# Separate tail for the last feed-forward group: down projection, rounding, residual and store in finer pieces

A Trainium2 kernel in raw Bass, reviewed for correctness before it was run.

## The reference

~~~python
import numpy as np
import jax
import jax.numpy as jnp
def _softmax(x, axis=-1):
    return jax.nn.softmax(x, axis=axis)
def _gelu(x):
    return jax.nn.gelu(x, approximate=True)
def _silu(x):
    return jax.nn.silu(x)
def _sigmoid(x):
    return jax.nn.sigmoid(x)
def _layernorm(x, axis=-1, eps=1e-05):
    m = jnp.mean(x, axis=axis, keepdims=True)
    v = jnp.var(x, axis=axis, keepdims=True)
    return (x - m) / jnp.sqrt(v + eps)
def _scatter_add(tgt, idx, src, axis=0):
    return tgt.at[idx].add(src)
def _segment_sum(src, seg, n):
    return jax.ops.segment_sum(src, seg, n)
kernel_name = 'mk_xattn_ffn_d1_seqx_r8_b8fdf1'
def setup_inputs(seed: int=0):
    np.random.seed(seed)
    _w = jnp.asarray
    def _rec_inputs():
        import jax
        import jax.numpy as jnp
        _rk = jax.random.key(seed)
        x = -0.0002928 + 1 * jax.random.normal(jax.random.fold_in(_rk, 1), (64, 64, 128), jnp.float32)
        _lenS = 64 - jax.random.randint(jax.random.fold_in(_rk, 7), (64,), 0, max(1, 64 // 4) + 1, jnp.int32)
        _lenS2 = 64 - jax.random.randint(jax.random.fold_in(_rk, 8), (64,), 0, max(1, 64 // 4) + 1, jnp.int32)
        _ctx_1024P = jax.random.normal(jax.random.fold_in(_rk, 11), (64, 16, 128), jnp.float32)
        _ctx_1024c = jax.random.dirichlet(jax.random.fold_in(_rk, 511), 0.3 * jnp.ones((16,), jnp.float32), (64, 64))
        _ctx_1024t = jnp.einsum('bsk,bkd->bsd', _ctx_1024c, _ctx_1024P)
        _ctx_1024t = _ctx_1024t * jax.lax.rsqrt(jnp.mean(jnp.square(_ctx_1024t)) + 1e-12) * 0.953939
        ctx_1024 = -1.39393e-06 + 0.999914 * (_ctx_1024t + 0.3 * jax.random.normal(jax.random.fold_in(_rk, 611), (64, 64, 128), jnp.float32))
        return (x, ctx_1024)
    x, ctx_1024 = _rec_inputs()
    def _L0_xattn_setup():
        import jax, jax.numpy as jnp
        import numpy as np
        DIM = 128
        H = 16
        DH = DIM // H
        EPS = 1.1920928955078125e-07
        def _rms_norm(t, gamma):
            var = jnp.mean(jnp.square(t), axis=-1, keepdims=True)
            return t * jax.lax.rsqrt(var + EPS) * gamma
        key = jax.random.key(seed)
        ks = jax.random.split(key, 6)
        b, n, m = (2, 256, 256)
        x = jax.random.normal(ks[0], (b, n, DIM), dtype=jnp.float32)
        c = jax.random.normal(ks[1], (b, m, DIM), dtype=jnp.float32)
        Wq = jax.random.normal(ks[2], (DIM, DIM), dtype=jnp.float32) * 0.02
        bq = jnp.zeros((DIM,), dtype=jnp.float32)
        Wkv = jax.random.normal(ks[3], (2 * DIM, DIM), dtype=jnp.float32) * 0.02
        bkv = jnp.zeros((2 * DIM,), dtype=jnp.float32)
        q_gamma = jnp.ones((DH,), dtype=jnp.float32)
        k_gamma = jnp.ones((DH,), dtype=jnp.float32)
        return {'x': x, 'c': c, 'Wq': Wq, 'bq': bq, 'Wkv': Wkv, 'bkv': bkv, 'q_gamma': q_gamma, 'k_gamma': k_gamma}
    _L0_xattn_all = _L0_xattn_setup()
    _L0_xattn_in = {k: v for k, v in _L0_xattn_all.items() if k in ('Wq', 'bq', 'Wkv', 'bkv', 'q_gamma', 'k_gamma')}
    del _L0_xattn_all
    def _L0_ffn_setup():
        import jax, jax.numpy as jnp
        import numpy as np
        MANT_BITS = 8
        _PWL_X = jnp.linspace(-4.0, 4.0, 33, dtype=jnp.float32)
        _PWL_Y = 0.5 * _PWL_X * (1.0 + jax.lax.erf(_PWL_X / jnp.sqrt(jnp.float32(2.0))))
        def float2fix(x, mantissa_bits):
            s = jnp.float32(2.0 ** mantissa_bits)
            q = jnp.round(x * s) / s
            return x + jax.lax.stop_gradient(q - x)
        def pwlin_gelu_basic(x, mantissa_bits_in, mantissa_bits_out):
            xq = float2fix(x, mantissa_bits_in)
            y = jnp.interp(xq, _PWL_X, _PWL_Y)
            y = jnp.where(xq > 4.0, xq, jnp.where(xq < -4.0, jnp.float32(0.0), y))
            return float2fix(y, mantissa_bits_out)
        key = jax.random.key(seed)
        k_x, k_w1, k_b1, k_w2, k_b2 = jax.random.split(key, 5)
        dim, ff_dim = (128, 512)
        B, S = (32, 64)
        sc1 = 1.0 / np.sqrt(dim)
        sc2 = 1.0 / np.sqrt(ff_dim)
        return {'x': jax.random.normal(k_x, (B, S, dim), dtype=jnp.float32), 'w1': jax.random.uniform(k_w1, (dim, ff_dim), jnp.float32, -sc1, sc1), 'b1': jax.random.uniform(k_b1, (ff_dim,), jnp.float32, -sc1, sc1), 'w2': jax.random.uniform(k_w2, (ff_dim, dim), jnp.float32, -sc2, sc2), 'b2': jax.random.uniform(k_b2, (dim,), jnp.float32, -sc2, sc2)}
    _L0_ffn_all = _L0_ffn_setup()
    _L0_ffn_in = {k: v for k, v in _L0_ffn_all.items() if k in ('w1', 'b1', 'w2', 'b2')}
    del _L0_ffn_all
    return {'x': x, 'ctx_1024': ctx_1024, 'L0_xattn_Wq': _L0_xattn_in['Wq'], 'L0_xattn_bq': _L0_xattn_in['bq'], 'L0_xattn_Wkv': _L0_xattn_in['Wkv'], 'L0_xattn_bkv': _L0_xattn_in['bkv'], 'L0_xattn_q_gamma': _L0_xattn_in['q_gamma'], 'L0_xattn_k_gamma': _L0_xattn_in['k_gamma'], 'L0_ffn_w1': _L0_ffn_in['w1'], 'L0_ffn_b1': _L0_ffn_in['b1'], 'L0_ffn_w2': _L0_ffn_in['w2'], 'L0_ffn_b2': _L0_ffn_in['b2']}
def reference(x, ctx_1024, L0_xattn_Wq, L0_xattn_bq, L0_xattn_Wkv, L0_xattn_bkv, L0_xattn_q_gamma, L0_xattn_k_gamma, L0_ffn_w1, L0_ffn_b1, L0_ffn_w2, L0_ffn_b2):
    import jax
    import jax.numpy as jnp
    def _L0_xattn_ref(x, c, Wq, bq, Wkv, bkv, q_gamma, k_gamma):
        import jax, jax.numpy as jnp
        import numpy as np
        DIM = 128
        H = 16
        DH = DIM // H
        EPS = 1.1920928955078125e-07
        def _rms_norm(t, gamma):
            var = jnp.mean(jnp.square(t), axis=-1, keepdims=True)
            return t * jax.lax.rsqrt(var + EPS) * gamma
        b, n, _ = x.shape
        m = c.shape[1]
        q = x @ Wq.T + bq
        q = q.reshape(b, n, H, DH).transpose(0, 2, 1, 3)
        kv = c @ Wkv.T + bkv
        kv = kv.reshape(b, m, H, DH, 2).transpose(0, 2, 1, 3, 4)
        k = kv[..., 0]
        v = kv[..., 1]
        q = _rms_norm(q, q_gamma)
        k = _rms_norm(k, k_gamma)
        scale = 1.0 / jnp.sqrt(jnp.asarray(DH, dtype=q.dtype))
        scores = jnp.einsum('bhnd,bhmd->bhnm', q, k) * scale
        attn = jax.nn.softmax(scores, axis=-1)
        out = jnp.einsum('bhnm,bhmd->bhnd', attn, v)
        out = out.transpose(0, 2, 1, 3).reshape(b, n, H * DH)
        return out
    def _L0_ffn_ref(x, w1, b1, w2, b2):
        import jax, jax.numpy as jnp
        import numpy as np
        MANT_BITS = 8
        _PWL_X = jnp.linspace(-4.0, 4.0, 33, dtype=jnp.float32)
        _PWL_Y = 0.5 * _PWL_X * (1.0 + jax.lax.erf(_PWL_X / jnp.sqrt(jnp.float32(2.0))))
        def float2fix(x, mantissa_bits):
            s = jnp.float32(2.0 ** mantissa_bits)
            q = jnp.round(x * s) / s
            return x + jax.lax.stop_gradient(q - x)
        def pwlin_gelu_basic(x, mantissa_bits_in, mantissa_bits_out):
            xq = float2fix(x, mantissa_bits_in)
            y = jnp.interp(xq, _PWL_X, _PWL_Y)
            y = jnp.where(xq > 4.0, xq, jnp.where(xq < -4.0, jnp.float32(0.0), y))
            return float2fix(y, mantissa_bits_out)
        h = jnp.einsum('bsd,df->bsf', x, w1) + b1
        h = float2fix(h, MANT_BITS)
        h = pwlin_gelu_basic(h, MANT_BITS, MANT_BITS)
        h = float2fix(h, MANT_BITS)
        out = jnp.einsum('bsf,fd->bsd', h, w2) + b2
        return float2fix(out, MANT_BITS)
    x = x + _L0_xattn_ref(_layernorm(x, axis=-1), ctx_1024, L0_xattn_Wq, L0_xattn_bq, L0_xattn_Wkv, L0_xattn_bkv, L0_xattn_q_gamma, L0_xattn_k_gamma)
    x = x + _L0_ffn_ref(_layernorm(x, axis=-1), L0_ffn_w1, L0_ffn_b1, L0_ffn_w2, L0_ffn_b2)
    return x
_drawn_inputs = setup_inputs
def setup_inputs(seed=0):
    import zlib
    import numpy as np
    out = dict(_drawn_inputs(seed))
    spreads = {'L0_xattn_bq': (0.0, 0.387),
     'L0_xattn_bkv': (0.0, 0.1),
     'L0_xattn_q_gamma': (1.0, 0.6),
     'L0_xattn_k_gamma': (1.0, 0.6)}
    factors = {'L0_ffn_b1': 3.306}
    for name, (base, spread) in spreads.items():
        noise = np.random.default_rng([zlib.crc32(name.encode()), seed]).standard_normal(out[name].shape)
        drawn = base * np.exp(spread * noise) if base else spread * noise
        out[name] = jnp.asarray(drawn.astype(out[name].dtype))
    for name, factor in factors.items():
        out[name] = (out[name] * factor).astype(out[name].dtype)
    return out
~~~

## The kernel before

This version passed the check below.

Parts that the change does not touch are left out, as marked.

~~~python
from contextlib import ExitStack
import numpy as np
import concourse.bass as bass
from concourse import mybir
F32 = mybir.dt.float32
F16 = mybir.dt.float16
I32 = mybir.dt.int32
ALU = mybir.AluOpType
ACT = mybir.ActivationFunctionType
AX = mybir.AxisListType
P = 128
BATCH, SEQ, DIM = 64, 64, 128
TOKENS = BATCH * SEQ
HEADS, DH = 16, 8
FF = 512
TILES = TOKENS // P
STEPS = TILES // 2
PAIRS = HEADS // 2
ROWS = 32
KT = HEADS * ROWS // P
SIDE = 2 * HEADS * ROWS
K_BASE = SIDE + ROWS
VW = 16
GT = 4
GROUPS = TILES // GT
GTOK = GT * P
CH = FF // P
UNITS = 2
UW = CH // UNITS * GTOK
SAFE_SCORE = 60.0
LOWEST_SHIFT = -60000.0
LN_EPS = 1e-5
RMS_EPS = 1.1920928955078125e-07
FIX = 256.0
ROUND = 12582912.0
SEG = 64
def xattn_ffn(nc, x_d, ctx_d, wq_d, bq_d, wkv_d, bkv_d, gq_d, gk_d, w1_d, b1_d, w2_d, b2_d, out_d):
# ... lines 38 to 45 left out
    with ctx:
        def sb(name, shape, dt=F32):
            return ctx.enter_context(nc.sbuf_tensor(name, shape, dt))
        def ps(name, shape, dt=F32):
            return ctx.enter_context(nc.psum_tensor(name, shape, dt))
# ... lines 51 to 114 left out
        bound_sq = sb("bound_sq", [P, 1])
        minus_max = sb("minus_max", [P, TILES * HEADS], F16)
        row_max = sb("row_max", [P, 4, KT])
        x_guard = sb("x_guard", [P, DIM])
        c_guard = sb("c_guard", [P, DIM])
        xn_guard = sb("xn_guard", [P, 1, DIM])
        x2T = [sb(f"x2T{k}", [P, GTOK]) for k in range(2)]
        hz = [sb(f"hz{u}", [P, UW]) for u in range(UNITS)]
        seg0 = [sb(f"seg0{u}", [P, UW]) for u in range(UNITS)]
        frac = [sb(f"frac{u}", [P, UW], I32) for u in range(UNITS)]
        g_lo = [sb(f"g_lo{k}", [P, UW]) for k in range(3)]
        y_raw = [sb(f"y_raw{u}", [P, UW]) for u in range(UNITS)]
        act_q = [sb(f"act_q{u}", [P, UW // GTOK, GTOK]) for u in range(UNITS)]
        bank_in = ps("bank_in", [P, 512])
        g_hi = ps("g_hi", [P, UW])
        bank_qk = g_hi[:, 0:512]
        bank_qkT = g_hi[:, 512:1024].bitcast(F16)
        bank_o = ps("bank_o", [P, 512])
        banks_s = [ps(f"banks_s{t}", [P, 1024]) for t in range(2)]
        def bank_s(i):
            return banks_s[i // 2][:, 512 * (i % 2):512 * (i % 2 + 1)]
        names = """wqkv_loaded small_loaded ffw_loaded identity_set identity_ready consts_set consts_ready
            b_zeroed v_zeroed parts_zeroed blocks_set w_transposed w_ready setup_dve gqk_ready bqk_ready ffn_ready
            x_loaded c_loaded c_free ln_stats ln_var ln_rstd xn_centred xn_ready
            in_t in_t_copied qk_proj qk_squared ms_ready ms_logged rms_ready qk_normed q_scaled
            hi_ready shift_ready lo_ready parts_t parts_t_copied0 parts_t_copied1 scores_ready probs_ready v_proj v_evac
            pv_done outT_copied out_back den_ready attn_ready x1_ready
            bound_sq_ready g_done g_loaded g_stats g_moments g_var g_rstd g_centred g_xn g_in_t g_in_copied
            g_qk g_squared g_ms g_logged g_rms g_normed g_scaled g_high g_parts_t g_parts_copied g_scores g_max
            ln2_stats ln2_var ln2_rstd xn2_ready x2_t x2_t_copied h_first hz_first h_proj hz_ready
            seg_ready frac_ready glo_ready ghi_ready rise_ready slope_done gelu0_done gelu1_done actq0_ready actq1_ready
            actq0_used ff_proj ffr_ready y_ready y_stored""".split()
        S = {n: ctx.enter_context(nc.semaphore(n)) for n in names}
        def wait(eng, name, value):
            if not isinstance(value, int) or value > 0:
                eng.wait_ge(S[name], value)
        def wait_alone(eng, name, value):
            wait(eng, name, value)
            if not isinstance(value, int):
                eng.nop(nofuse=True)
        block = ctx.enter_context(nc.Block())
        SAFE_BITS = int(np.float32((SAFE_SCORE / DH) ** 2).view(np.int32))
        def guarded(eng, tile_stages):
            eng.wait_ge(S["bound_sq_ready"], 1)
            bits = eng.value_load(bound_sq[0:1, 0:1].bitcast(I32))
            with eng.If(bits > SAFE_BITS):
                with eng.Fori(0, TILES) as t:
                    tile_stages(t)
                eng.wait_ge(S["g_done"], TILES + 1)
        def tok(step_or_group, tile, tiles_per):
            return bass.ds((step_or_group * tiles_per + tile) * P, P)
        LOOP_FROM, LOOP_TO = 2, STEPS - 4
        @block.sync
        def _(sp):
            def load_x(s):
                wait(sp, "x_loaded", s * 16)
                sp.dma_start(x_all[:, bass.ds(s * 2 * P, 2 * P)].rearrange("p (t d) -> p t d", t=2),
                             x_tok[:, bass.ds(s * 2, 2), :]).then_inc(S["x_loaded"], 16)
            def load_c(s, par):
                wait(sp, "c_loaded", s * 16)
                wait(sp, "c_free", s * 16 if not isinstance(s, int) or s > 1 else 0)
                sp.dma_start(c_in[par][:], c_tok[:, bass.ds(s * 2, 2), :]).then_inc(S["c_loaded"], 16)
            load_x(0)
            for gg in range(2):
                for half in range(2):
                    at = B_Q + 64 * gg + 32 * half
                    sp.dma_start(b_rows[:, at:at + 32].rearrange("p (i d) -> p i d", d=DH),
                                 bq_d[64 * gg:64 * gg + 64].rearrange("(i f d) -> f i d", f=2, d=DH)[half].unsqueeze(0).to_broadcast([3, 4, DH])).then_inc(S["small_loaded"], 16)
            for dst, src in (
                             (bkv_rep[:], bkv_d.unsqueeze(0).to_broadcast([P, 2 * DIM])),
                             (gq_rep[:], gq_d.unsqueeze(0).to_broadcast([P, DH])),
                             (gk_rep[:], gk_d.unsqueeze(0).to_broadcast([P, DH]))):
                sp.dma_start(dst, src).then_inc(S["small_loaded"], 16)
            load_c(0, 0)
            load_x(1)
            load_c(1, 1)
            load_x(2)
            load_x(3)
            for dst, src in ((w1[:], w1_d), (w2[:], w2_v),
                             (b_rows[:, B_1:B_2], b1_d.unsqueeze(0).to_broadcast([3, FF])),
                             (b_rows[:, B_2:B_END], b2_d.unsqueeze(0).to_broadcast([3, DIM]))):
                sp.dma_start(dst, src).then_inc(S["ffw_loaded"], 16)
            def guard(t):
                sp.wait_ge(S["g_done"], t + 1)
                sp.dma_start(x_guard[:], x_tok[:, t, :]).then_inc(S["g_loaded"], 16)
                sp.dma_start(c_guard[:], c_tok[:, t, :]).then_inc(S["g_loaded"], 16)
            guarded(sp, guard)
            with sp.Fori(1, STEPS // 2 - 1) as j:
                load_c(2 * j, 0)
                load_x(2 * j + 2)
                load_c(2 * j + 1, 1)
                load_x(2 * j + 3)
            load_c(STEPS - 2, 0)
            load_c(STEPS - 1, 1)
            with sp.Fori(0, GROUPS) as g:
                sp.wait_ge(S["y_ready"], g + 1)
                sp.dma_start(out_tok[:, bass.ds(g * GT, GT), :],
                             x_all[:, bass.ds(g * GTOK, GTOK)].rearrange("p (t d) -> p t d", t=GT)).then_inc(S["y_stored"], 16)
            sp.wait_ge(S["y_stored"], 16 * GROUPS)
        @block.gpsimd
        def _(pool):
            g = nc.gpsimd
            g.memset(ident[:], 0.0).then_inc(S["identity_set"], 1)
            pool.wait_ge(S["identity_set"], 1)
            g.affine_select(out=ident[:], in_=ident[:], compare_op=ALU.not_equal, fill=1.0, base=0,
                            pattern=[[-1, P]], channel_multiplier=1).then_inc(S["identity_ready"], 1)
            g.memset(ln_eps[:], LN_EPS).then_inc(S["consts_set"], 1)
            g.memset(minus_half[:], -0.5).then_inc(S["consts_set"], 1)
            pool.wait_ge(S["consts_set"], 2)
            def layer_norm(out, x, mean, spread, times, n, sems, count):
                var_done, rstd_done, centred, done = (S[name] for name in sems)
                g.tensor_scalar(var_eps[:, 0:n], spread, times, LN_EPS, ALU.mult, ALU.add).then_inc(var_done, 1)
                g.tensor_tensor(out, x.rearrange("p (t d) -> p t d", t=n), mean.to_broadcast([P, n, DIM]), ALU.subtract).then_inc(centred, 1)
                pool.wait_ge(var_done, count)
                g.tensor_tensor(rstd[:, 0:n], var_eps[:, 0:n], minus_half[:, 0:n], ALU.pow).then_inc(rstd_done, 1)
                pool.wait_ge(centred, count)
                pool.wait_ge(rstd_done, count)
                g.tensor_tensor(out, out, rstd[:, 0:n].unsqueeze(2).to_broadcast([P, n, DIM]), ALU.mult).then_inc(done, 1)
            def norm_x(s):
                wait(pool, "ln_stats", s + 1)
                wait_alone(pool, "in_t", s)
                layer_norm(xn[:], x_all[:, bass.ds(s * 2 * P, 2 * P)], stats[:, :, 1:2], stats[:, :, 2], 1.0 / DIM, 2,
                           ("ln_var", "ln_rstd", "xn_centred", "xn_ready"), s + 1)
            def rstd_x2(s):
                wait(pool, "ln2_stats", s + 1)
                wait_alone(pool, "xn2_ready", 2 * s)
                g.tensor_scalar(var_eps2[:], stats2[:, :, 2], 1.0 / DIM, LN_EPS, ALU.mult, ALU.add).then_inc(S["ln2_var"], 1)
                pool.wait_ge(S["ln2_var"], s + 1)
                g.tensor_tensor(rstd2[:], var_eps2[:], minus_half[:], ALU.pow).then_inc(S["ln2_rstd"], 1)
            def scale_q(s):
                wait(pool, "qk_normed", s + 1)
                q = qk_hat[:, 0, :, :].rearrange("p t (h d) -> p (t h) d", d=DH)
                g.tensor_tensor(q, q, gqk[:, :].unsqueeze(1).to_broadcast([P, 2 * HEADS, DH]),
                                ALU.mult).then_inc(S["q_scaled"], 1)
            def lows(s):
                wait(pool, "hi_ready", s + 1)
                wait(pool, "parts_t", 2 * s)
                g.tensor_tensor(low_slot, qk_hat[:].rearrange("p w t (h d) -> p w (t h) d", d=DH), high_slots[:, :, :, 0, :],
                                ALU.subtract).then_inc(S["lo_ready"], 1)
            def residual(s):
                wait(pool, "attn_ready", s + 1)
                xs = x_all[:, bass.ds(s * 2 * P, 2 * P)]
                g.tensor_tensor(xs, xs, attn[:], ALU.add).then_inc(S["x1_ready"], 1)
            def step(s):
                if runs(s + 2, STEPS):
# ... lines 260 to 270 left out
            g.memset(parts[:], 0.0).then_inc(S["parts_zeroed"], 1)
            pool.wait_ge(S["parts_zeroed"], 1)
            g.memset(slot(1, 3)[:, :, 0], 1.0).then_inc(S["parts_zeroed"], 1)
            pool.wait_ge(S["v_zeroed"], 2)
            for k in range(2):
                for half in range(2):
                    wait(pool, "blocks_set", 2 * k + half)
                    g.memset(v_blk[k][64 * half:64 * half + 64, :, :, half, DH:DH + 1].rearrange("p b q e -> p b (q e)"), 1.0).then_inc(S["blocks_set"], 1)
            pool.wait_ge(S["blocks_set"], 4)
            pool.wait_ge(S["gqk_ready"], 1)
            def guard(t):
                wait_alone(pool, "g_moments", t + 1)
                layer_norm(xn_guard[:], x_guard[:], moments[:, :, 0:1], moments[:, :, 1], 1.0, 1, ("g_var", "g_rstd", "g_centred", "g_xn"), t + 1)
            guarded(pool, guard)
            for s in range(-1, LOOP_FROM):
                step(s)
            with pool.Fori(LOOP_FROM // 2, LOOP_TO // 2) as j:
                step(2 * j)
                step(2 * j + 1)
            for s in range(LOOP_TO, STEPS - 1):
                step(s)
            def f_interpolate(gr, u):
                n = UNITS * gr + u
                wait(pool, "slope_done", n + 1)
                if gr + 1 < GROUPS:
                    wait(pool, "frac_ready", n + UNITS + 1)
                g.tensor_tensor(y_raw[u][:], g_lo[n % 3][:], y_raw[u][:], ALU.add).then_inc(S[f"gelu{u}_done"], 1)
            step(STEPS - 1)
            rstd_x2(STEPS - 2)
            residual(STEPS - 1)
            rstd_x2(STEPS - 1)
            for gr in range(GROUPS - 1):
                f_interpolate(gr, 0)
                f_interpolate(gr, 1)
            f_interpolate(GROUPS - 1, 0)
        @block.scalar
        def _(act):
            a = nc.scalar
            for dst, src in ((wq_raw[:], wq_d), (wkv_raw[:], wkv_v)):
                act.dma_start(dst, src).then_inc(S["wqkv_loaded"], 16)
            a.preload_act_table_set("natural_log_exp_and_others")
            def copy_in(s):
                wait(act, "in_t", s + 1)
                wait(act, "v_proj", s)
                a.activation(xcT[:].rearrange("p a t n -> p (a t n)"), bank_in[:], ACT.Copy).then_inc(S["in_t_copied"], 1)
            def square(s):
                wait(act, "qk_proj", s + 1)
                wait(act, "ms_ready", s)
                a.activation(qk_sq[:].rearrange("p t q d -> p (t q d)"), bank_qk, ACT.Square).then_inc(S["qk_squared"], 1)
            def rms(s):
                wait(act, "ms_ready", s + 1)
                a.activation(ms_ln[:], ms[:], ACT.Ln, bias=rms_eps[:], scale=1.0 / DH).then_inc(S["ms_logged"], 1)
                wait(act, "ms_logged", s + 1)
                wait(act, "qk_normed", s)
# ... lines 325 to 352 left out
            def guard(t):
# ... lines 354 to 357 left out
                act.wait_ge(S["g_ms"], t + 1)
                a.activation(ms_ln[:, 0:2 * HEADS], ms[:, 0:2 * HEADS], ACT.Ln, bias=rms_eps[:], scale=1.0 / DH).then_inc(S["g_logged"], 1)
                act.wait_ge(S["g_logged"], t + 1)
                a.activation(rms_inv[:, 0:2 * HEADS], ms_ln[:, 0:2 * HEADS], ACT.Exp, scale=-0.5).then_inc(S["g_rms"], 1)
# ... lines 362 to 371 left out
            def copy_x2(gr):
                wait(act, "x2_t", gr + 1)
                wait(act, "h_proj", UNITS * (gr - 1))
                a.activation(x2T[gr % 2][:], bank_in[:], ACT.Copy).then_inc(S["x2_t_copied"], 1)
            def round_hidden(gr, u):
                n = UNITS * gr + u
                wait(act, "h_proj", n + 1)
                wait(act, "frac_ready", n - 1)
                a.activation(hz[u][:], banks_s[u][:], ACT.Identity, bias=round_c[:]).then_inc(S["hz_ready"], 1)
            def gelu_low(gr, u):
                n = UNITS * gr + u
                wait(act, "seg_ready", n + 1)
                if n >= 3:
                    wait(act, f"gelu{(n - 3) % 2}_done", (n - 3) // 2 + 1)
                a.activation(g_lo[n % 3][:], seg0[u][:], ACT.Gelu, bias=gelu_lo[:], scale=1.0 / FIX).then_inc(S["glo_ready"], 1)
            def gelu_high(gr, u):
                n = UNITS * gr + u
                wait(act, "slope_done", n)
                if n == 0:
                    act.wait_ge(S["hz_first"], 1)
                    act.wait_ge(S["parts_t_copied1"], STEPS)
                a.activation(g_hi[:], seg0[u][:], ACT.Gelu, bias=gelu_hi[:], scale=1.0 / FIX).then_inc(S["ghi_ready"], 1)
            def round_out_ff(gr):
                wait(act, "ff_proj", gr + 1)
                a.activation(bank_o[:], bank_o[:], ACT.Identity, bias=round_out[:]).then_inc(S["ffr_ready"], 1)
            def unit(stage, n):
                if n < UNITS * GROUPS:
                    stage(n // UNITS, n % UNITS)
            def group(gr):
                n = UNITS * gr
                unit(gelu_high, n + 1)
                unit(gelu_low, n + 2)
                unit(round_hidden, n + 3)
                if gr >= 1:
                    round_out_ff(gr - 1)
                unit(gelu_high, n + 2)
                unit(gelu_low, n + 3)
                unit(round_hidden, n + 4)
                if gr + 3 < GROUPS:
                    copy_x2(gr + 3)
            def round_first(c):
                act.wait_ge(S[("h_first", "h_proj")[c]], 1)
                a.activation(hz[0][:, GTOK * c:GTOK * (c + 1)], (bank_qk, bank_in[:])[c], ACT.Identity,
                             bias=round_c[:]).then_inc(S[("hz_first", "hz_ready")[c]], 1)
            last = STEPS - 1
            step(last - 1)
            copy_parts(last)
            copy_x2(0)
            copy_outT(last - 1)
            round_first(0)
            for i in range(4):
                exps(last, i)
            round_first(1)
            copy_outT(last)
            a.preload_act_table(ACT.Gelu)
            copy_x2(1)
            round_hidden(0, 1)
            gelu_low(0, 0)
            gelu_high(0, 0)
            copy_x2(2)
            gelu_low(0, 1)
            round_hidden(1, 0)
            for gr in range(GROUPS):
                group(gr)
            round_out_ff(GROUPS - 1)
        @block.vector
        def _(dve):
            v = nc.vector
            for dst, value in ((rms_eps, RMS_EPS), (round_c, ROUND), (round_out, ROUND / FIX),
                               (gelu_lo, -ROUND / FIX), (gelu_hi, (SEG - ROUND) / FIX)):
                v.memset(dst[:], value).then_inc(S["setup_dve"], 1)
            v.memset(b_parts[:], 0.0).then_inc(S["b_zeroed"], 1)
            for k in range(2):
                v.memset(v_blk[k][:, :, :, :, :].rearrange("p b q h e -> p (b q h e)"), 0.0).then_inc(S["v_zeroed"], 1)
            v.memset(minus_max[:], 0.0).then_inc(S["g_done"], 1)
            def by_token(s):
                return x_all[:, bass.ds(s * 2 * P, 2 * P)].rearrange("p (t d) -> p d t", t=2)
            def ln_statistics(s):
                wait(dve, "x_loaded", (s + 1) * 16)
                wait(dve, "xn_ready", s)
                v.bn_stats(stats[:].rearrange("p t e -> p (t e)"), by_token(s)).then_inc(S["ln_stats"], 1)
            def ln2_statistics(s):
                wait(dve, "x1_ready", s + 1)
                wait(dve, "xn2_ready", 2 * s)
                v.bn_stats(stats2[:].rearrange("p t e -> p (t e)"), by_token(s)).then_inc(S["ln2_stats"], 1)
            def norm_x2(s):
                wait(dve, "ln2_rstd", s + 1)
                for t in range(2):
                    v.tensor_scalar(xn2_all[:, tok(s, t, 2)], x_all[:, tok(s, t, 2)], stats2[:, t, 1:2], rstd2[:, t:t + 1],
                                    ALU.subtract, ALU.mult).then_inc(S["xn2_ready"], 1)
            def mean_square(s):
                wait(dve, "qk_squared", s + 1)
                wait(dve, "ms_logged", s)
                v.tensor_reduce(ms[:], qk_sq[:].rearrange("p w t (h d) -> p (w t h) d", d=DH), AX.X, ALU.add).then_inc(S["ms_ready"], 1)
            def normalise(s):
                wait(dve, "rms_ready", s + 1)
# ... lines 468 to 472 left out
            def highs(s):
                if isinstance(s, int) and s == 0:
                    dve.wait_ge(S["parts_zeroed"], 2)
                wait(dve, "q_scaled", s + 1)
# ... lines 477 to 485 left out
            def bias_v(s, par):
                wait(dve, "v_proj", s + 1)
                wait(dve, "pv_done", s - 1)
                for half in range(2):
                    rows = slice(64 * half, 64 * half + 64)
                    v.tensor_tensor(v_blk[par][rows, :, :, half, 0:DH],
                                    bank_in[rows, 0:4 * 64].rearrange("p (b q d) -> p b q d", b=4, d=DH),
                                    bv_rep[rows, :, :, :].rearrange("p i g d -> p (i g) d").unsqueeze(1).to_broadcast([64, 4, PAIRS, DH]),
                                    ALU.add).then_inc(S["v_evac"], 1)
            def heads_out(s):
                wait(dve, "out_back", s + 1)
# ... lines 497 to 525 left out
            for gg in range(2):
                kvT = bank_qk[:, DIM + DIM * gg:2 * DIM + DIM * gg].rearrange("p (h d e) -> p h d e", d=DH, e=2)
                for half in range(2):
                    v.tensor_copy(wkT[:, 8 * gg + 4 * half:8 * gg + 4 * half + 4, :], kvT[:, half::2, :, 0]).then_inc(S["w_ready"], 1)
                    v.tensor_copy(wvT[:, half, :, gg, :], kvT[:, half::2, :, 1]).then_inc(S["w_ready"], 1)
            done = 5
            def setup(instruction, then=True):
# ... lines 533 to 535 left out
                if then:
                    dve.wait_ge(S["setup_dve"], done)
            def bias_parts(cols, stage, ready):
                if stage == 0:
                    setup(v.tensor_copy(b_hi[:, cols], b_rows[:, cols]))
# ... lines 541 to 547 left out
                else:
                    v.scalar_tensor_tensor(b_parts[0:3, cols], b_rest[:, cols], ident[0:3, 2:3], b_pick[:, cols],
                                           ALU.mult, ALU.add).then_inc(S[ready], 1)
            dve.wait_ge(S["small_loaded"], 16 * 7)
            dve.wait_ge(S["identity_ready"], 1)
# ... lines 553 to 570 left out
            def guard(t):
# ... lines 572 to 575 left out
                dve.wait_ge(S["g_squared"], t + 1)
                v.tensor_reduce(ms[:, 0:2 * HEADS], qk_sq[:, 0, :, :].rearrange("p q (h d) -> p (q h) d", d=DH), AX.X, ALU.add).then_inc(S["g_ms"], 1)
                dve.wait_ge(S["g_rms"], t + 1)
                hat = qk_hat[:, 0, :, :].rearrange("p t (h d) -> p (t h) d", d=DH)
# ... lines 580 to 598 left out
            def ffn_weights():
                dve.wait_ge(S["ffw_loaded"], 16 * 4)
                v.tensor_scalar(w1[:], w1[:], FIX, None, ALU.mult).then_inc(S["ffn_ready"], 1)
                setup(v.tensor_scalar(b_rows[:, B_1:B_2], b_rows[:, B_1:B_2], FIX, None, ALU.mult))
            step(-2, 0)
# ... lines 604 to 616 left out
            def f_segment(gr, u):
                n = UNITS * gr + u
                wait(dve, "hz_ready", n + 1)
                wait(dve, "ghi_ready", n - 1)
                wait(dve, "glo_ready", n - 1)
# ... lines 622 to 626 left out
            def f_rise(gr, u):
                n = UNITS * gr + u
                wait(dve, "ghi_ready", n + 1)
                wait(dve, "glo_ready", n + 1)
                v.tensor_tensor(g_hi[:], g_hi[:], g_lo[n % 3][:], ALU.subtract).then_inc(S["rise_ready"], 1)
            def f_slope(gr, u):
                n = UNITS * gr + u
                wait(dve, "rise_ready", n + 1)
                wait(dve, "frac_ready", n + 1)
                wait(dve, f"actq{u}_ready", gr)
                v.scalar_tensor_tensor(y_raw[u][:], g_hi[:], 1.0 / SEG, frac[u][:], ALU.mult, ALU.mult).then_inc(S["slope_done"], 1)
            def f_round(gr, u):
                wait(dve, f"gelu{u}_done", gr + 1)
                wait(dve, ("actq0_used", "ff_proj")[u], gr)
                v.tensor_scalar(act_q[u][:].rearrange("p c n -> p (c n)"), y_raw[u][:], ROUND / FIX, ROUND / FIX, ALU.add, ALU.subtract).then_inc(S[f"actq{u}_ready"], 1)
            def f_out(gr):
                wait(dve, "ffr_ready", gr + 1)
                xs = x_all[:, gr * GTOK:(gr + 1) * GTOK]
                v.scalar_tensor_tensor(xs, bank_o[:], ROUND / FIX, xs, ALU.subtract, ALU.add).then_inc(S["y_ready"], 1)
            def group(gr):
                f_rise(gr, 0)
                f_slope(gr, 0)
                if gr >= 1:
                    f_round(gr - 1, 1)
                if gr + 1 < GROUPS:
                    f_segment(gr + 1, 0)
                    f_fraction(gr + 1, 0)
                if gr == 0:
                    norm_x2(STEPS - 1)
                f_rise(gr, 1)
                f_slope(gr, 1)
                if gr >= 1:
                    f_out(gr - 1)
                f_round(gr, 0)
                if gr + 1 < GROUPS:
                    f_segment(gr + 1, 1)
                    f_fraction(gr + 1, 1)
            ln2_statistics(STEPS - 2)
            norm_x2(STEPS - 2)
            f_segment(0, 0)
            f_fraction(0, 0)
            heads_out(STEPS - 1)
            f_segment(0, 1)
            f_fraction(0, 1)
            ln2_statistics(STEPS - 1)
            for gr in range(GROUPS):
                group(gr)
            last = GROUPS - 1
            dve.wait_ge(S["slope_done"], UNITS * GROUPS)
            v.tensor_tensor(y_raw[1][:], g_lo[(UNITS * GROUPS - 1) % 3][:], y_raw[1][:], ALU.add).then_inc(S["gelu1_done"], 1)
            f_round(last, 1)
            f_out(last)
        @block.tensor
        def _(pe):
            t_ = nc.tensor
            pe.wait_ge(S["wqkv_loaded"], 16 * 2)
            pe.wait_ge(S["identity_ready"], 1)
            t_.transpose(bank_qk[:, 0:DIM], wq_raw[:], ident[:])
            for c in range(2):
                last = t_.transpose(bank_qk[:, DIM * (c + 1):DIM * (c + 2)], wkv_raw[:, c, :], ident[:])
            last.then_inc(S["w_transposed"], 1)
            def bias(bank, b0, width, times):
                t_.matmul(bank.rearrange("p (t d) -> p t d", t=times), ones16[:],
                          b_parts[:, b0:b0 + width].unsqueeze(1).to_broadcast([P, times, width]), start=True, stop=False)
            def transpose_in(s, par):
                wait(pe, "c_loaded", (s + 1) * 16)
                wait(pe, "v_evac", 2 * s)
                for t in range(2):
                    last = t_.transpose(bank_in[:, P * (2 + t):P * (3 + t)], c_in[par][:, t, :], ident[:])
                last.then_inc(S["c_free"], 32 if isinstance(s, int) and s == 0 else 16)
                wait(pe, "xn_ready", s + 1)
                for t in range(2):
                    last = t_.transpose(bank_in[:, P * t:P * t + P], xn[:, t, :], ident[:])
                last.then_inc(S["in_t"], 1)
            def project_qk(s):
                if isinstance(s, int) and s == 0:
                    pe.wait_ge(S["bqk_ready"], 1)
                wait(pe, "qk_normed", s)
                t_.matmul(bank_qk.rearrange("p (w t d) -> p w t d", w=2, t=2), ones16[:],
                          b_parts[:, B_Q:B_1].rearrange("p (w d) -> p w d", w=2).unsqueeze(2).to_broadcast([P, 2, 2, DIM]), start=True, stop=False)
                wait(pe, "in_t_copied", s + 1)
                for t in range(2):
                    for which, w in ((0, wqT[:]), (1, wkT[:].rearrange("p h d -> p (h d)"))):
                        out = bank_qk[:, DIM * (2 * which + t):DIM * (2 * which + t + 1)]
                        last = t_.matmul(out, xcT[:, which, t, :], w, start=False, stop=(t == 1 and which == 1))
                last.then_inc(S["qk_proj"], 1)
            def project_v(s):
                wait(pe, "in_t_copied", s + 1)
                for b in range(4):
                    for half in range(2):
                        w = wvT[:, half, :, :, :].rearrange("p i g d -> p (i g d)")
                        last = t_.matmul(bank_in[64 * half:64 * half + 64, 64 * b:64 * b + 64],
                                         xcT[:, 1, b // 2, 64 * (b % 2):64 * (b % 2) + 64], w, start=True, stop=True)
                last.then_inc(S["v_proj"], 1)
# ... lines 721 to 791 left out
            def guard(t):
                pe.wait_ge(S["g_xn"], t + 1)
                t_.transpose(bank_in[:, 0:P], xn_guard[:, 0, :], ident[:])
                t_.transpose(bank_in[:, P:2 * P], c_guard[:], ident[:]).then_inc(S["g_in_t"], 1)
                pe.wait_ge(S["bqk_ready"], 1)
                bias(bank_qk[:, 0:2 * DIM], B_Q, 2 * DIM, 1)
                pe.wait_ge(S["g_in_copied"], t + 1)
                t_.matmul(bank_qk[:, 0:DIM], xcT[:, 0, 0, :], wqT[:], start=False, stop=False)
                t_.matmul(bank_qk[:, DIM:2 * DIM], xcT[:, 1, 0, :], wkT[:].rearrange("p h d -> p (h d)"),
                          start=False, stop=True).then_inc(S["g_qk"], 1)
                pe.wait_ge(S["g_high"], 2 * t + 2)
                for which in range(2):
# ... lines 804 to 828 left out
            def transpose_x2(gr):
                wait(pe, "xn2_ready", GT * (gr + 1))
                wait(pe, "x2_t_copied", gr)
                for t in range(GT):
# ... lines 833 to 835 left out
            def hidden(gr, u):
                n = UNITS * gr + u
                wait(pe, "x2_t_copied", gr + 1)
                wait(pe, "hz_ready", n - 1)
                for c in range(CH // UNITS):
                    f0 = P * (CH // UNITS * u + c)
# ... lines 842 to 844 left out
                last.then_inc(S["h_proj"], 1)
            def down(gr, u):
                if u == 0:
                    if gr == 0:
                        pe.wait_ge(S["attn_ready"], STEPS)
                    wait(pe, "y_ready", gr)
                wait(pe, f"actq{u}_ready", gr + 1)
                if u == 0:
                    bias(bank_o[:], B_2, DIM, GT)
                for t in range(GT):
                    out = bank_o[:, DIM * t:DIM * t + DIM]
                    for c in range(CH // UNITS):
                        last = t_.matmul(out, act_q[u][:, c, P * t:P * t + P], w2[:, CH // UNITS * u + c, :],
                                         start=False, stop=(u == UNITS - 1 and t == GT - 1 and c == CH // UNITS - 1))
                last.then_inc(S[("actq0_used", "ff_proj")[u]], 1)
            def group(gr):
                if gr >= 1:
                    down(gr - 1, 1)
                if gr + 2 < GROUPS:
                    hidden(gr + 2, 0)
                if gr + 3 < GROUPS:
                    transpose_x2(gr + 3)
                down(gr, 0)
                if gr + 2 < GROUPS:
                    hidden(gr + 2, 1)
            def hidden_first(c):
                out = (bank_qk, bank_in[:])[c]
                t_.matmul(out, b_parts[:, B_1 + P * c:B_1 + P * c + P], ones_row[:], start=True, stop=False)
                t_.matmul(out, w1[:, P * c:P * c + P], x2T[0][:], start=False, stop=True).then_inc(S[("h_first", "h_proj")[c]], 1)
            last_step = STEPS - 1
            pe.wait_ge(S["v_evac"], 2 * STEPS)
            transpose_x2(0)
            transpose_parts(last_step, 0)
            times_v(last_step - 1, 0, 0)
            transpose_parts(last_step, 1)
            times_v(last_step - 1, 1, 0)
            pe.wait_ge(S["ffn_ready"], 2)
            pe.wait_ge(S["qk_normed"], STEPS)
            pe.wait_ge(S["x2_t_copied"], 1)
            hidden_first(0)
            scores(last_step, 0)
            scores(last_step, 1)
            hidden_first(1)
            out_back(last_step - 1)
            for t in range(2):
                times_v(last_step, t, 1)
            pe.wait_ge(S["probs_ready"], 4 * STEPS)
            hidden(0, 1)
            pe.wait_ge(S["hz_ready"], 1)
            transpose_x2(1)
            out_back(last_step)
            hidden(1, 0)
            hidden(1, 1)
            transpose_x2(2)
            for gr in range(GROUPS):
                group(gr)
            down(GROUPS - 1, 1)
_INS = ['x', 'ctx_1024', 'L0_xattn_Wq', 'L0_xattn_bq', 'L0_xattn_Wkv', 'L0_xattn_bkv', 'L0_xattn_q_gamma',
        'L0_xattn_k_gamma', 'L0_ffn_w1', 'L0_ffn_b1', 'L0_ffn_w2', 'L0_ffn_b2']
_OUTS = [((BATCH, SEQ, DIM), 'float32')]
def kernel(**inputs):
    import numpy as _np
    import concourse.bacc as _bacc
    from concourse import mybir as _mybir
    from concourse.bass_utils import run_bass_kernel_spmd as _run
    nc = _bacc.Bacc("TRN2", target_bir_lowering=False, num_devices=1)
    arrays, args = {}, []
    for name in _INS:
        a = _np.ascontiguousarray(inputs[name])
        arrays[f"in_{name}_dram"] = a
        args.append(nc.dram_tensor(f"in_{name}_dram", a.shape, _mybir.dt.from_np(a.dtype), kind="ExternalInput").ap())
    for i, (shape, dtype) in enumerate(_OUTS):
        dt = _mybir.dt.from_np(_np.dtype(dtype))
        args.append(nc.dram_tensor(f"out_{i}_dram", shape, dt, kind="ExternalOutput").ap())
    xattn_ffn(nc, *args)
    r = _run(nc, [arrays], core_ids=[0])
    return _np.asarray(r.results[0]["out_0_dram"])
~~~

## The change

The end of the kernel is a serial chain: the last GELU sum, rounding, down projection, output rounding, residual add and store. The change takes the last group out of the common path. It accumulates that group's output in the idle first bank of `banks_s[0]`, so the projection need not wait for `bank_o`. It then runs the second unit in two column chunks, and the output rounding, residual and store in two token halves, so that Vector, Tensor, Scalar and the store DMA overlap. The Pool engine's last interpolation is also held until the previous group's activation has been rounded.

~~~diff
--- before.py
+++ after.py
@@ -142,9 +142,9 @@
             bound_sq_ready g_done g_loaded g_stats g_moments g_var g_rstd g_centred g_xn g_in_t g_in_copied
             g_qk g_squared g_ms g_logged g_rms g_normed g_scaled g_high g_parts_t g_parts_copied g_scores g_max
             ln2_stats ln2_var ln2_rstd xn2_ready x2_t x2_t_copied h_first hz_first h_proj hz_ready
             seg_ready frac_ready glo_ready ghi_ready rise_ready slope_done gelu0_done gelu1_done actq0_ready actq1_ready
-            actq0_used ff_proj ffr_ready y_ready y_stored""".split()
+            actq0_used ff_proj ffr_ready y_ready y_stored tail_sum tail_act tail_proj tail_rounded tail_ready""".split()
         S = {n: ctx.enter_context(nc.semaphore(n)) for n in names}
         def wait(eng, name, value):
             if not isinstance(value, int) or value > 0:
                 eng.wait_ge(S[name], value)
@@ -205,13 +205,18 @@
                 load_c(2 * j + 1, 1)
                 load_x(2 * j + 3)
             load_c(STEPS - 2, 0)
             load_c(STEPS - 1, 1)
-            with sp.Fori(0, GROUPS) as g:
+            with sp.Fori(0, GROUPS - 1) as g:
                 sp.wait_ge(S["y_ready"], g + 1)
                 sp.dma_start(out_tok[:, bass.ds(g * GT, GT), :],
                              x_all[:, bass.ds(g * GTOK, GTOK)].rearrange("p (t d) -> p t d", t=GT)).then_inc(S["y_stored"], 16)
-            sp.wait_ge(S["y_stored"], 16 * GROUPS)
+            t0 = TILES - GT
+            sp.wait_ge(S["tail_ready"], 1)
+            sp.dma_start(out_tok[:, t0:t0 + 2, :], x_all[:, P * t0:P * (t0 + 2)].rearrange("p (t d) -> p t d", t=2)).then_inc(S["y_stored"], 16)
+            sp.wait_ge(S["tail_ready"], 2)
+            sp.dma_start(out_tok[:, t0 + 2:t0 + 4, :], x_all[:, P * (t0 + 2):P * (t0 + 4)].rearrange("p (t d) -> p t d", t=2)).then_inc(S["y_stored"], 16)
+            sp.wait_ge(S["y_stored"], 16 * (GROUPS + 1))
         @block.gpsimd
         def _(pool):
             g = nc.gpsimd
             g.memset(ident[:], 0.0).then_inc(S["identity_set"], 1)
@@ -293,8 +298,10 @@
                 n = UNITS * gr + u
                 wait(pool, "slope_done", n + 1)
                 if gr + 1 < GROUPS:
                     wait(pool, "frac_ready", n + UNITS + 1)
+                else:
+                    wait(pool, "actq1_ready", gr)
                 g.tensor_tensor(y_raw[u][:], g_lo[n % 3][:], y_raw[u][:], ALU.add).then_inc(S[f"gelu{u}_done"], 1)
             step(STEPS - 1)
             rstd_x2(STEPS - 2)
             residual(STEPS - 1)
@@ -432,9 +439,12 @@
             gelu_low(0, 1)
             round_hidden(1, 0)
             for gr in range(GROUPS):
                 group(gr)
-            round_out_ff(GROUPS - 1)
+            for half in range(2):
+                act.wait_ge(S["tail_proj"], half + 1)
+                y = banks_s[0][:, 2 * DIM * half:2 * DIM * half + 2 * DIM]
+                a.activation(y, y, ACT.Identity, bias=round_out[:]).then_inc(S["tail_rounded"], 1)
         @block.vector
         def _(dve):
             v = nc.vector
             for dst, value in ((rms_eps, RMS_EPS), (round_c, ROUND), (round_out, ROUND / FIX),
@@ -671,12 +681,23 @@
             ln2_statistics(STEPS - 1)
             for gr in range(GROUPS):
                 group(gr)
             last = GROUPS - 1
+            lo = g_lo[(UNITS * GROUPS - 1) % 3]
             dve.wait_ge(S["slope_done"], UNITS * GROUPS)
-            v.tensor_tensor(y_raw[1][:], g_lo[(UNITS * GROUPS - 1) % 3][:], y_raw[1][:], ALU.add).then_inc(S["gelu1_done"], 1)
-            f_round(last, 1)
-            f_out(last)
+            dve.wait_ge(S["ff_proj"], last)
+            for c in range(2):
+                cols = slice(GTOK * c, GTOK * c + GTOK)
+                v.tensor_tensor(y_raw[1][:, cols], lo[:, cols], y_raw[1][:, cols], ALU.add).then_inc(S["tail_sum"], 1)
+            for c in range(2):
+                dve.wait_ge(S["tail_sum"], c + 1)
+                v.tensor_scalar(act_q[1][:, c, :], y_raw[1][:, GTOK * c:GTOK * c + GTOK], ROUND / FIX, ROUND / FIX,
+                                ALU.add, ALU.subtract).then_inc(S["tail_act"], 1)
+            for half in range(2):
+                dve.wait_ge(S["tail_rounded"], half + 1)
+                xs = x_all[:, last * GTOK + 2 * DIM * half:last * GTOK + 2 * DIM * half + 2 * DIM]
+                v.scalar_tensor_tensor(xs, banks_s[0][:, 2 * DIM * half:2 * DIM * half + 2 * DIM], ROUND / FIX, xs,
+                                       ALU.subtract, ALU.add).then_inc(S["tail_ready"], 1)
         @block.tensor
         def _(pe):
             t_ = nc.tensor
             pe.wait_ge(S["wqkv_loaded"], 16 * 2)
@@ -895,11 +916,25 @@
             out_back(last_step)
             hidden(1, 0)
             hidden(1, 1)
             transpose_x2(2)
-            for gr in range(GROUPS):
+            for gr in range(GROUPS - 1):
                 group(gr)
-            down(GROUPS - 1, 1)
+            down(GROUPS - 2, 1)
+            last = GROUPS - 1
+            pe.wait_ge(S["hz_ready"], UNITS * GROUPS)
+            bias(banks_s[0][:, 0:GTOK], B_2, DIM, GT)
+            pe.wait_ge(S["actq0_ready"], GROUPS)
+            for t in range(GT):
+                for c in range(2):
+                    t_.matmul(banks_s[0][:, DIM * t:DIM * t + DIM], act_q[0][:, c, P * t:P * t + P], w2[:, c, :], start=False, stop=False)
+            for c in range(2):
+                pe.wait_ge(S["tail_act"], c + 1)
+                for t in range(GT):
+                    product = t_.matmul(banks_s[0][:, DIM * t:DIM * t + DIM], act_q[1][:, c, P * t:P * t + P], w2[:, 2 + c, :],
+                                        start=False, stop=(c == 1 and t == GT - 1))
+                    if c == 1 and t % 2 == 1:
+                        product.then_inc(S["tail_proj"], 1)
 _INS = ['x', 'ctx_1024', 'L0_xattn_Wq', 'L0_xattn_bq', 'L0_xattn_Wkv', 'L0_xattn_bkv', 'L0_xattn_q_gamma',
         'L0_xattn_k_gamma', 'L0_ffn_w1', 'L0_ffn_b1', 'L0_ffn_w2', 'L0_ffn_b2']
 _OUTS = [((BATCH, SEQ, DIM), 'float32')]
 def kernel(**inputs):
~~~

## The check

The check is the build for the chip, then a run in the instruction-level simulator with its race detector on. The run must end, and the outputs must be finite and agree with the reference within bounds. The ways it can end:

A. it passes
B. a data race: two accesses to the same memory (SBUF, PSUM or DRAM) that nothing orders, a PSUM bank conflict among them
C. a semaphore race: a wait that different increments can meet, or an increment or clear that is not ordered with a wait and can change what the wait sees
D. deadlock or hang: instructions wait on each other for ever, whether the build finds the cycle, the simulator stops, or the run times out
E. NaN or inf turns up in an output or on the way
F. wrong values: finite, but they differ from the reference by more than the check allows
G. a read of memory that was never written or still holds another tile's data, or an access out of bounds
H. the build refuses the kernel: no space, an operand or instruction that the hardware rules do not allow, or a check of the builder such as low-precision accumulation
I. the chip stops the program with an error

## The review, before the run

With `GROUPS` = 8 and `UNITS` = 2, `GTOK` is 512 and `UW` is 1024.

**Counts and progress**
- `hz_ready` reaches 16: one increment from `round_first(1)` and 15 from `round_hidden`. PE's wait for 16 therefore covers ACT's last read of `banks_s[0]` (n = 14).
- `down` now runs for groups 0 to 6, so `actq0_used` and `ff_proj` both end at 7. `f_round(7,0)` needs `actq0_used` 7, `f_out(6)` needs `ffr_ready` 7, and the DVE tail needs `ff_proj` 7. All are reachable.
- `actq0_ready` reaches 8 in DVE `group(7)`.
- Pool's new wait is for `actq1_ready` 7. That comes from `f_round(6,1)`, which needs `gelu1_done` 7 from Pool's own earlier `f_interpolate(6,1)`. There is no cycle.
- `y_ready` ends at 7, which matches the shortened SP loop. `y_stored` gets 7·16 + 2·16 = 144 = `16 * (GROUPS + 1)`.
- `tail_sum`, `tail_act`, `tail_proj`, `tail_rounded` and `tail_ready` each get two increments, all from one engine in order, and are waited at 1 and 2.

**SBUF**
- `act_q[1]` is rewritten after `dve.wait_ge(S["ff_proj"], last)`, so `down(6,1)` has finished reading it. PE reads chunk 0 while DVE writes chunk 1, and the two are disjoint.
- `lo` is `g_lo[0]`, and DVE already waited `glo_ready` 16 in `f_rise(7,1)`. Pool's last interpolation uses `g_lo[2]` and `y_raw[0]`, which are separate tiles.
- The `tail_sum` wait separates each sum from its rounding on the same engine.
- `x_all` columns 3584:3840 and 3840:4096 match tiles 28–29 and 30–31. Each store waits for its own half.

**Numerics and written bits**
- The bias with `start=True` covers all 512 columns of the bank, and everything after it accumulates. The weight chunks, `ROUND / FIX` and residual arithmetic are unchanged.
- ACT reads half 0 before the only `stop=True` matmul (t = 3, c = 1) has been issued. The PSUM page permits a synchronised read inside an open group on the hardware; whether the check does is a smaller doubt.

**PSUM bank ownership (least trust)**
All four output tiles occupy `banks_s[0][:, 0:512]`: 512 fp32 columns, exactly one 2 KiB bank, on all 128 partitions.

In the last chunk, PE signals from inside its loop: `if c == 1 and t % 2 == 1: product.then_inc(S["tail_proj"], 1)`. The first increment comes after t = 1, and PE then goes straight on to t = 2 and t = 3, writing columns 256:512. ACT wakes on `act.wait_ge(S["tail_proj"], half + 1)` with value 1 and reads and writes columns 0:256 in place.

The columns are disjoint, but the bank and all four quadrants are the same. Nothing orders the t = 2 and t = 3 matmuls against that activation. PE waits for nothing from ACT there, and ACT does not wait for 2.

The same pattern follows between ACT and DVE. DVE starts half 0 at `tail_rounded` 1 and reads the bank. ACT needs only `tail_proj` 2 before it reads and writes half 1 of that bank.

The Trainium skill's PSUM page says that two engines on one bank and quadrant collide even at disjoint columns, and that guarding must be by bank, not address. The visible earlier code keeps to this. `hidden_first` puts its two pieces in `bank_qk` and `bank_in`, `round_hidden` waits for the whole unit, and the old `round_out_ff` waited for all of `ff_proj`. No visible precedent shows the check accepting two engines in one bank at once.

The overlap is also real in time, since two matmuls are still queued when ACT is released. Putting the halves in the two banks of `banks_s[0]` would remove PE against ACT and ACT against DVE together.

The remaining uncertainty is whether the detector works by bank or only by bytes. By bytes, every pair above is disjoint and the version would pass.

Chances: A 0.23, B 0.68, C 0.02, D 0.01, E 0.01, F 0.01, G 0.02, H 0.01, I 0.01.

Forecast: B.

## The result

The version failed with a data race.

~~~text
PsumBankConflict: PSUM bank conflict (core 0): Activation READ(banks_s0) and the earlier PE WRITE(banks_s0) both use PSUM bank 4, partitions 0-31, and nothing orders them: the earlier instruction is PE instruction #2363 and engine Activation is only synchronized with PE instructions through #2361. Two engines may not access one 2048-byte PSUM bank within the same 32-partition quadrant at the same time, reads included and whether or not their bytes overlap (here partitions 0-127 on PE and 0-127 on Activation): the bank is one single-ported RAM per partition and the hardware does not arbitrate. On trn2 the NEFF runs to completion and NRT reports TRAINIUM_NC_ERROR_TYPE_PSUM_COLLISION (NRT_EXEC_COMPLETED_WITH_ERR, code 1004), a colliding read can return corrupted data and a colliding Activation or DVE write is mostly dropped; measured for every pairing of a PE write, an Activation read or write and a DVE read or write in one block, clean across quadrants and across banks. Order the two with a semaphore wait, or put them on different banks. (neuron-cc's scheduler fences such pairs, in a pass concourse does not run; Tile serializes the accesses to each PSUM bank.)
Prior Instruction I-3413 :  PE Matmult out=[dt.float32@banks_s0_set+384:[[1024, 128], [1, 128]]] in=[dt.float32@w2_set+384:[[512, 128], [1, 128]], dt.float32@act_q1_set+896:[[1024, 128], [1, 128]]] start_tensor_calc=False stop_tensor_calc=True tile_size=(128, 128) tile_position=(0, 0)  update:S[tail_proj]++1
Current Instruction I-990 : ACT Activation wait:S[tail_proj]>=1 out=[dt.float32@banks_s0_set:[[1024, 128], [1, 256]]] in=[dt.float32@banks_s0_set:[[1024, 128], [1, 256]], dt.float32@round_out_set:[[1, 128], [1, 1]], 1, 0] func=ActivationFunctionType.Identity  update:S[tail_rounded]++1
~~~

## The repair

A later version passed the same check. Against the failing version:

~~~diff
--- before.py
+++ after.py
@@ -436,19 +436,19 @@
             gelu_low(0, 0)
             gelu_high(0, 0)
             copy_x2(2)
             gelu_low(0, 1)
             round_hidden(1, 0)
             for gr in range(GROUPS):
                 group(gr)
             for half in range(2):
                 act.wait_ge(S["tail_proj"], half + 1)
-                y = banks_s[0][:, 2 * DIM * half:2 * DIM * half + 2 * DIM]
+                y = banks_s[0][:, GTOK * half:GTOK * half + 2 * DIM]
                 a.activation(y, y, ACT.Identity, bias=round_out[:]).then_inc(S["tail_rounded"], 1)
         @block.vector
         def _(dve):
             v = nc.vector
             for dst, value in ((rms_eps, RMS_EPS), (round_c, ROUND), (round_out, ROUND / FIX),
                                (gelu_lo, -ROUND / FIX), (gelu_hi, (SEG - ROUND) / FIX)):
                 v.memset(dst[:], value).then_inc(S["setup_dve"], 1)
             v.memset(b_parts[:], 0.0).then_inc(S["b_zeroed"], 1)
             for k in range(2):
@@ -689,19 +689,19 @@
                 cols = slice(GTOK * c, GTOK * c + GTOK)
                 v.tensor_tensor(y_raw[1][:, cols], lo[:, cols], y_raw[1][:, cols], ALU.add).then_inc(S["tail_sum"], 1)
             for c in range(2):
                 dve.wait_ge(S["tail_sum"], c + 1)
                 v.tensor_scalar(act_q[1][:, c, :], y_raw[1][:, GTOK * c:GTOK * c + GTOK], ROUND / FIX, ROUND / FIX,
                                 ALU.add, ALU.subtract).then_inc(S["tail_act"], 1)
             for half in range(2):
                 dve.wait_ge(S["tail_rounded"], half + 1)
                 xs = x_all[:, last * GTOK + 2 * DIM * half:last * GTOK + 2 * DIM * half + 2 * DIM]
-                v.scalar_tensor_tensor(xs, banks_s[0][:, 2 * DIM * half:2 * DIM * half + 2 * DIM], ROUND / FIX, xs,
+                v.scalar_tensor_tensor(xs, banks_s[0][:, GTOK * half:GTOK * half + 2 * DIM], ROUND / FIX, xs,
                                        ALU.subtract, ALU.add).then_inc(S["tail_ready"], 1)
         @block.tensor
         def _(pe):
             t_ = nc.tensor
             pe.wait_ge(S["wqkv_loaded"], 16 * 2)
             pe.wait_ge(S["identity_ready"], 1)
             t_.transpose(bank_qk[:, 0:DIM], wq_raw[:], ident[:])
             for c in range(2):
                 last = t_.transpose(bank_qk[:, DIM * (c + 1):DIM * (c + 2)], wkv_raw[:, c, :], ident[:])
@@ -916,28 +916,32 @@
             out_back(last_step)
             hidden(1, 0)
             hidden(1, 1)
             transpose_x2(2)
             for gr in range(GROUPS - 1):
                 group(gr)
             down(GROUPS - 2, 1)
             last = GROUPS - 1
             pe.wait_ge(S["hz_ready"], UNITS * GROUPS)
-            bias(banks_s[0][:, 0:GTOK], B_2, DIM, GT)
+            for half in range(2):
+                bias(banks_s[0][:, GTOK * half:GTOK * half + 2 * DIM], B_2, DIM, 2)
+            def out_tile(t):
+                c0 = GTOK * (t // 2) + DIM * (t % 2)
+                return banks_s[0][:, c0:c0 + DIM]
             pe.wait_ge(S["actq0_ready"], GROUPS)
             for t in range(GT):
                 for c in range(2):
-                    t_.matmul(banks_s[0][:, DIM * t:DIM * t + DIM], act_q[0][:, c, P * t:P * t + P], w2[:, c, :], start=False, stop=False)
+                    t_.matmul(out_tile(t), act_q[0][:, c, P * t:P * t + P], w2[:, c, :], start=False, stop=False)
             for c in range(2):
                 pe.wait_ge(S["tail_act"], c + 1)
                 for t in range(GT):
-                    product = t_.matmul(banks_s[0][:, DIM * t:DIM * t + DIM], act_q[1][:, c, P * t:P * t + P], w2[:, 2 + c, :],
-                                        start=False, stop=(c == 1 and t == GT - 1))
+                    product = t_.matmul(out_tile(t), act_q[1][:, c, P * t:P * t + P], w2[:, 2 + c, :],
+                                        start=False, stop=(c == 1 and t % 2 == 1))
                     if c == 1 and t % 2 == 1:
                         product.then_inc(S["tail_proj"], 1)
 _INS = ['x', 'ctx_1024', 'L0_xattn_Wq', 'L0_xattn_bq', 'L0_xattn_Wkv', 'L0_xattn_bkv', 'L0_xattn_q_gamma',
         'L0_xattn_k_gamma', 'L0_ffn_w1', 'L0_ffn_b1', 'L0_ffn_w2', 'L0_ffn_b2']
 _OUTS = [((BATCH, SEQ, DIM), 'float32')]
 def kernel(**inputs):
     import numpy as _np
     import concourse.bacc as _bacc
     from concourse import mybir as _mybir
~~~

## Which parts matter

Each of these was run through the same check:

- the repair without its part at lines 445 to 445 (from `y = banks_s[0][:, 2 * DIM * half:2 * DIM * half + 2 * DIM]`) of the failing version: failed with a data race ("PsumBankConflict: PSUM bank conflict (core 0): DVE READ(banks_s0) and the earlier Activation WRITE(banks_s0) both use PSUM bank 4, partitions 0-31, and nothing orders them: the earlier instruction is Activation instruction #228 and engine DVE is only synchronized with Activation instructions through #227. Two engines may not access one 2048-byte PSUM bank within the same 32-partition quadrant at the same time, reads included and whether or not their bytes overlap (here partitions 0-127 on Activation and 0-127 on DVE): the bank is one single-ported RAM pe")
- the repair without its part at lines 698 to 698 (from `v.scalar_tensor_tensor(xs, banks_s[0][:, 2 * DIM * half:2 * DIM * half`) of the failing version: gave wrong values ("output 0 (64, 64, 128): relative error 1.186e+04 (under 2e-2 is asked for); farthest at (60, 48, 29): -49736.45703125 for 1.3102833032608032")
- the repair without its part at lines 929 to 929 (from `t_.matmul(banks_s[0][:, DIM * t:DIM * t + DIM], act_q[0][:, c, P * t:P`) of the failing version: gave wrong values ("output 0 (64, 64, 128): relative error 3.523e-02 (under 2e-2 is asked for); farthest at (62, 12, 99): -0.20130175352096558 for 0.3768235146999359")
- only the part of the repair at lines 445 to 445 (from `y = banks_s[0][:, 2 * DIM * half:2 * DIM * half + 2 * DIM]`) of the failing version: failed with a data race, as before
- only the part of the repair at lines 698 to 698 (from `v.scalar_tensor_tensor(xs, banks_s[0][:, 2 * DIM * half:2 * DIM * half`) of the failing version: failed with a data race, as before
- only the part of the repair at lines 925 to 925 (from `bias(banks_s[0][:, 0:GTOK], B_2, DIM, GT)`) of the failing version: failed with a data race, as before

## Why

**The fault.** The last group's four output tiles share one PSUM bank. `bias(banks_s[0][:, 0:GTOK], B_2, DIM, GT)` and the matmuls into `banks_s[0][:, DIM * t:DIM * t + DIM]` cover columns 0 to 511. That is 512 fp32 columns, or 2048 bytes per partition, which the tool calls bank 4. The change then hands the result over in two halves of that same bank.

PE signals inside its loop with `product.then_inc(S["tail_proj"], 1)`, after t = 1 and after t = 3 of chunk c = 1. ACT starts half 0 at `act.wait_ge(S["tail_proj"], half + 1)`, so it needs the value 1.

**How the message arises.** The prior instruction writes `banks_s0_set+384`, reads `w2_set+384` and `act_q1_set+896`, and carries the `tail_proj` increment.
- Column 384 is t = 3.
- `w2` offset 384 is chunk 2 + c = 3, so c = 1.
- `act_q[1]` offset 896 is 512 + 384, which agrees with both.

The current instruction waits for `tail_proj` ≥ 1 and works in place on columns 0 to 255, so it is ACT's half 0. ACT is ordered only through PE #2361, and t = 3 is #2363. Only t = 2 lies between t = 1 and t = 3, so #2361 fits t = 1. No wait orders the t = 3 write against the activation. Their columns are disjoint, but the bank and the quadrants are the same.

A second pair lay behind it. DVE starts half 0 at `tail_rounded` 1, while ACT may be rounding half 1 in the same bank. By the code, no wait orders PE's t = 2 and t = 3 writes against that DVE read either.

**What the repair does.** It puts tiles 2 and 3 in the second bank of `banks_s[0]`, which has 1024 columns, starting at column `GTOK`. PE then finishes half 1 in one bank while ACT rounds half 0 in the other, and DVE and ACT are kept apart in the same way. This cures the fault, because the conflicting accesses no longer share a bank.

**What the runs decide.**
- Without the ACT line (445), PE against ACT is gone, but the check reports a DVE read against an ACT write in bank 4. This confirms the second pair, and that the ACT line removes it.
- Without the DVE line (698), no race is reported, but the values are wrong. DVE reads columns 256 to 511, where the repair no longer puts a result, and subtracts `ROUND / FIX` = 49152 from them. The reported −49736 is of that size.
- Without the first-unit matmul line (929), the relative error is 3.523e-02. Tiles 2 and 3 of unit 0 are still sent to columns 256 to 511, which nobody reads, so that share is missing from the output.
- The ACT line, the DVE line or the bias part (925) alone leaves the race as before. In each of these PE still writes tiles 2 and 3 into the first bank.

By the code, PE against ACT is parted by `out_tile(t)` in the second matmul loop. The ACT line parts ACT from DVE. The DVE line and the first-unit matmul line keep the data consistent with the new layout. The split bias gives each bank its own `start=True`, since one matmul may target only one bank.

**Not settled.** No run isolates the second loop's `out_tile(t)` or its changed `stop`, nor leaves out the bias part. The semaphore, store and Pool wait changes appear unchanged in the passing version, so with the two-bank layout they do not fail the check. Making ACT wait for `tail_proj` 2 and DVE for `tail_rounded` 2 before touching the bank should also order these pairs, at the price of the overlap (not run).

## On a chip

Yes, whenever the accesses overlap in time. The Trainium skill's page "PSUM — Partial Sum Buffer" and the tool message say that such a pair raises `PSUM_COLLISION` with status 1004, that a colliding read can return wrong data, and that a colliding ScalarE or VectorE write is mostly dropped, disjoint columns included. This version was not run on a chip.

## The review in hindsight

The review was right. The deciding step was to set the bank's extent beside the place of the signal: "512 fp32 columns, exactly one 2 KiB bank", then the first increment after t = 1 while PE "goes straight on to t = 2 and t = 3". It treated disjoint columns as no defence. It also named the ACT against DVE pair, which the run without line 445 later reported, and it proposed the two-bank layout that the repair uses. It left open whether the detector works by bank or by bytes, and the message settles that as by bank.

There is one small flaw. It says "ACT reads half 0 before the only `stop=True` matmul (t = 3, c = 1) has been issued". Nothing in the code fixes that order. The report lists that very `stop=True` matmul as the earlier instruction. The accurate claim is that the two are unordered, and that was enough for the forecast.

## What to carry to other kernels

When a change splits a PSUM result into pieces so that the next engine can start early, compute which 2 KiB bank and which 32-partition quadrants each piece occupies. Disjoint columns of one bank do not separate two engines, reads included. Check every pair of engines that touches the bank, here PE with ACT, ACT with DVE and PE with DVE, because curing one can expose the next. If pieces move to another bank, move every writer and reader together: here, leaving out the DVE line or the first-unit matmul line gave wrong values with no race reported.
